# A change to a kernel

A Trainium2 kernel in raw Bass. Each change is traced through the code before it is run; then its result is given, and at the end why.

## The inputs

The reference program's inputs, by name, type and shape:

~~~text
L0_attn_x: float32 [16, 1024, 512]
L0_attn_Wq: float32 [512, 512]
L0_attn_bq: float32 [512]
L0_attn_Wk: float32 [512, 512]
L0_attn_bk: float32 [512]
L0_attn_Wv: float32 [512, 512]
L0_attn_bv: float32 [512]
L0_attn_Wo: float32 [512, 512]
L0_attn_bo: float32 [512]
L0_ffn_gate_w: float32 [8, 512]
L0_ffn_w1: float32 [8, 512, 512]
L0_ffn_b1: float32 [8, 512]
L0_ffn_w2: float32 [8, 512, 512]
L0_ffn_b2: float32 [8, 512]
~~~

## The kernel

This version passes the check below. Parts that the changes do not touch are left out, as marked.

~~~python
from contextlib import ExitStack
import numpy as np
import concourse.bass as bass
import concourse.mybir as mybir
F32 = mybir.dt.float32
F32R = mybir.dt.float32r
I32 = mybir.dt.int32
ALU = mybir.AluOpType
ACT = mybir.ActivationFunctionType
AXX = mybir.AxisListType.X
P = 128
# ... lines 12 to 17 stand in the diff
E = 8
EH = E // 2
DH = D // 2
HW = DH + EH
# ... lines 22 to 24 left out
CREDIT = 2
NBANK = 6
# ... lines 27 to 32 left out
HEADS_OF_PASSES = [(g, j) for a in range(2) for h in range(2) for g in (2 * a, 2 * a + 1) for j in (2 * h, 2 * h + 1)]
NUM_ROWS = [((2 * a + col // 2) * HPG + 2 * h + col % 2) * HD + e for h in range(2) for a in range(2)
            for col in range(HPG) for e in range(HD)]
def scores_of(c):
    return [("S", (c, j)) for j in range(HPG)]
# ... lines 38 to 60 left out
USES = ring_uses()
BANK = {u: n % NBANK for n, u in enumerate(USES)}
# ... lines 63 to 69 left out
def uses_of(parts):
    if parts == ("attn",):
        return ring_uses_alone()
    return [u for u in USES if u[0] != "SKIP" and part_of(*u) in parts]
def per_bank(parts):
# ... lines 75 to 82 stand in the diff
        return self.parts == ("attn",)
    def bank(self, u):
        return BANK_ALONE[u] if self.alone() else BANK[u]
    def lin(self, k, off, c=0):
        return self.i * (2 * k) + (k * off + c)
    def before(self, k):
        return self.base[k] if isinstance(self.i, int) else self.i * (2 * per_bank(ALL)[k]) + self.base[k]
    def use(self, u):
        k = self.bank(u)
        rank = sum(self.bank(v) == k for v in uses_of(self.parts)[:uses_of(self.parts).index(u)])
        n = self.base[k] + rank
        return n if isinstance(self.i, int) else self.i * (2 * per_bank(ALL)[k]) + n
    def claimed(self, u):
        return self.use(u) + CREDIT
    def freed(self, u):
        return self.use(u) + (1 + CREDIT)
    def filled(self, u):
        return self.use(u) + 1
def banks_of(*kinds):
    return sorted({BANK[u] for u in USES if u[0] in kinds})
class Sem:
    def __init__(self, handle, credit=0):
        self.handle, self.credit = handle, credit
    def at(self, n):
        n = n + self.credit
        assert not isinstance(n, int) or n > 0, "a wait that holds from the start"
        return n
CHOOSE_STEPS, SHIFTED, Z_LINKS = 19, 2, 6
def attention(nc, ctx, io, n_blocks, keepers, capacity):
    z_all, ident, ones, keep, any_kept = (keepers[n] for n in ("z_all", "ident", "ones", "keep", "any_kept"))
    x_t = io["x"].rearrange("(n p) d -> n p d", p=P)
# ... lines 114 to 120 stand in the diff
    def ps(name, shape):
        return ctx.enter_context(nc.psum_tensor(name, shape, F32))[:]
    def sem(name, credit=0):
        return Sem(ctx.enter_context(nc.semaphore(name)), credit)
# ... lines 125 to 133 left out
    q_div = sb("q_div", [P, 2, KD, BT])
    k_t = sb("k_t", [P, 2, KD, BT])
    k_sum = sb("k_sum", [P, KD, BT])
    k_carry = sb("k_carry", [P, KD])
    e_tmp = sb("e_tmp", [P, 2, BT])
# ... lines 139 to 145 stand in the diff
    res = sb("res", [P, 2, D])
    den = sb("den", [P, BT // 2])
# ... lines 148 to 154 stand in the diff
    head_cols = sb("head_cols", [P, 2, HD])
    spread = sb("spread", [P, 2, P], F32R)
    bias = sb("bias", [P, 2, KD])
# ... lines 158 to 176 left out
    count = sb("count", [P, 6, E])
    top_prob = sb("top_prob", [P, 8 * TPB])
    z_a = sb("z_a", [P, TPB, E])
    z_b = sb("z_b", [P, TPB, E])
    neg_half = sb("neg_half", [P, TPB])
# ... lines 182 to 188 stand in the diff
        return ap.to_broadcast([ap.shape[0], ap.shape[1], n])
    def repeat(ap, n):
        return ap.unsqueeze(1).to_broadcast([ap.shape[0], n, ap.shape[1]])
    stages = {"wk_t": k_t[:, 0], "wq_t": q_raw, "wv_t": v_tok, "wo_t": k_t[:, 1], "wo": q_div[:, 0]}
    split_of = {"wk_t": w_k, "wq_t": w_q, "wv_t": w_v, "wo_t": w_o}
    BY_COLUMNS = ("wk_t", "wq_t")
    SPLITS = [(name, g) for g in range(KD) for name in BY_COLUMNS] + [("wv_t", None), ("wo_t", None)]
    LOADS = SPLITS[:-2] + [("wo", None)] + SPLITS[-2:]
    w_load = {(name, g): sem(f"load_{name}{'' if g is None else g}") for name, g in LOADS}
    ready = {name: sem(f"ready_{name}") for name in split_of}
    col_load, row_load, ident_set, const_set = (sem("col_load"), sem("row_load"), sem("ident_set"),
# ... lines 200 to 206 stand in the diff
    gate_columns = {"wv_t": lambda ap: ap[:, :, :, DH:HW],
                    "wo_t": lambda ap: ap.rearrange("p k h w -> p (k h) w")[:, :, DH:HW]}
    def weights(name, g):
        stage, w = stages[name], split_of[name]
        if name in BY_COLUMNS:
            cols = slice(g * P, (g + 1) * P)
# ... lines 213 to 228 left out
    def split_high(act, name, g=None):
        act.wait_ge(w_load[name, g].handle, 16)
        stage, parts = weights(name, g)
        act.activation(parts[0], stage, ACT.Copy).then_inc(high_split.handle, 1)
    def split_low(dve, name, g=None):
        dve.wait_ge(high_split.handle, SPLITS.index((name, g)) + 1)
        stage, parts = weights(name, g)
# ... lines 236 to 249 left out
    def set_from_constants(dve):
        dve.wait_ge(const_set.handle, CONSTS)
        rows = row_of_group.rearrange("p (s h j) -> p s h j", s=2, h=2)
# ... lines 253 to 264 left out
        dve.tensor_copy(g_sum, num_ps[:, 1, 0:E]).then_inc(ready["wo_t"].handle, 1)
        dve.tensor_copy(g_bo, num_ps[:, 1, E:2 * E]).then_inc(ready["wo_t"].handle, 1)
# ... lines 267 to 274 left out
    def sum_columns(pe):
        pe.wait_ge(bias_set.handle, BIASES)
        pe.wait_ge(const_set.handle, CONSTS)
        for f in range(KD):
            mm = pe.matmul(num_ps[:, 1, 0:2 * E], ones, gates[:, f, :], start=f == 0, stop=f == KD - 1)
        mm.then_inc(gate_sums.handle, 1)
# ... lines 281 to 284 left out
        pool.affine_select(out=ident, in_=ident, compare_op=ALU.not_equal, fill=1.0, base=0,
                           pattern=[[-1, P]], channel_multiplier=1).then_inc(ident_set.handle, 1)
    def set_constants(pool):
        n = [2]
        def link(ins):
            ins.then_inc(const_set.handle, 1)
# ... lines 291 to 299 stand in the diff
        link(pool.affine_select(out=head_of_row, in_=head_of_row, compare_op=ALU.is_ge, fill=0.0, base=HD - 1,
                                pattern=[[HD, HPG]], channel_multiplier=-1))
        link(pool.memset(head_cols, 0.0))
# ... lines 303 to 308 left out
        for g in range(KD):
            link(pool.affine_select(out=row_of_group, in_=row_of_group, compare_op=ALU.not_equal, fill=1.0,
                                    base=-g * HD, pattern=[[-1, 2 * 2 * HPG]], channel_multiplier=1))
# ... lines 312 to 314 left out
    full = [sem(f"ring_full{k}") for k in range(NBANK)]
    free = [sem(f"ring_free{k}", CREDIT) for k in range(NBANK)]
    x_load = [sem(f"x_load{c}") for c in range(TPB)]
    xf_load, rows_out, rows_load = sem("xf_load"), sem("rows_out"), sem("rows_load")
    res_load = [sem(f"res_load{n}") for n in range(2)]
    stored = [sem(f"stored{n}", 16) for n in range(2)]
    x_stat, x_aggr, x_var, x_rstd, x_centred, x_normed = (sem("x_stat"), sem("x_aggr"), sem("x_var"),
                                                          sem("x_rstd"), sem("x_centred"), sem("x_normed"))
# ... lines 323 to 329 stand in the diff
    o_hi, o_lo, res_bias = sem("o_hi"), sem("o_lo", CREDIT), sem("res_bias")
    x1_stat, x1_aggr = sem("x1_stat", CREDIT), sem("x1_aggr")
    gx_link, gx_done, z_link, z_done = sem("gx_link"), sem("gx_done", CREDIT), sem("z_link"), sem("z_done", CREDIT)
    waited = {e.engine: sem(f"waited_{n}") for n, e in enumerate((nc.sync, nc.vector, nc.gpsimd))}
# ... lines 334 to 336 left out
    base_m1 = [int(k < TPB) for k in range(NBANK)]
    base_0 = [a + b for a, b in zip(base_m1, per_bank(("proj", "turn")))]
    def base_at(t):
        return [a + b * t for a, b in zip(base_0, per_bank(ALL))]
# ... lines 341 to 363 stand in the diff
    z_rstd, z_last = sem("z_rstd"), sem("z_last")
    scratch = (den, rden_high.bitcast(F32))
    PARTS = [(0, 8), (8, 16), (16, 24), (24, n_blocks - 3), (n_blocks - 3, n_blocks - 1), (n_blocks - 1, n_blocks)]
    def part_begun(t):
        return [m for m, (a, b) in enumerate(PARTS[:4]) if b == t]
# ... lines 369 to 374 left out
    def _(sp):
# ... lines 376 to 390 left out
        def spread_moments(st):
# ... lines 392 to 397 left out
            rows = moments_dram[a % 2].rearrange("(o p) c s -> o (p c s)", o=1).to_broadcast([P, P * TPB * 2])
            sp.dma_start(x_rows.rearrange("q p c s -> q (p c s)"), rows).then_inc(rows_load.handle, 16)
        def send_keys(b, c):
            if (b, c) not in KEY_TILES:
                return
            n = KEY_TILES.index((b, c))
            sp.wait_ge(keys_turned.handle, n + 1)
            if n > 1:
                sp.wait_ge(keys_in[n % 2].handle, 16 * HPG * (n // 2))
            sp.dma_start(keys_dram[n % 2], k_turned).then_inc(keys_out.handle, 16)
        def fetch_keys(b, c):
            if (b, c) not in KEY_TILES:
                return
            n = KEY_TILES.index((b, c))
# ... lines 412 to 418 stand in the diff
                             ).then_inc(keys_in[n % 2].handle, 16)
        def load_res(st, off, c):
            if not (off == 0 and c < 2 and isinstance(st.i, int)):
                sp.wait_ge(stored[c % 2].handle, stored[c % 2].at(st.lin(TPB // 2 * 16, off, c // 2 * 16)))
                sp.sem_inc(waited[sp.engine].handle, 1)
                sp.wait_ge(x1_stat.handle, x1_stat.at(st.lin(TPB, off, c - 1)))
# ... lines 425 to 427 left out
        def store(st, c):
            u = ("O", (c, 1))
            sp.wait_ge(free[st.bank(u)].handle, st.freed(u))
# ... lines 431 to 433 left out
        def body(st):
# ... lines 435 to 447 left out
            for c in range(TPB):
                last = c == TPB - 1
                nxt = (t + 1, 0) if last else (t, c + 1)
                if c == 0 and not st.alone():
# ... lines 452 to 455 left out
                    if st.has("turn"):
                        load_features(st)
                if c == 1 and not st.alone():
                    send_keys(t, 2)
                if not st.has("proj") and c:
# ... lines 461 to 472 stand in the diff
                    send_keys(t + 1, 0)
                    fetch_keys(t + 1, 0)
                if last and t == n_blocks - 2:
                    send_keys(t + 1, 1)
                    fetch_keys(t + 1, 1)
# ... lines 478 to 483 left out
        for s in stored:
            sp.wait_ge(s.handle, s.at(n_blocks * TPB // 2 * 16))
            sp.sem_inc(waited[sp.engine].handle, 1)
    @block.tensor
    def _(pe):
        def turn_first(c):
            pe.wait_ge(free[c].handle, free[c].at(0))
            pe.wait_ge(x_normed.handle, x_normed.at(c + 1))
            for k in range(KD):
                mm = pe.transpose(ring[:, c, k * P:(k + 1) * P], x_tok[:, c, k * P:(k + 1) * P], ident)
            mm.then_inc(full[c].handle, 1)
        def project(st, kind, g):
# ... lines 496 to 500 left out
            for k in range(KD):
                for a, b in ((0, 0), (0, 1), (1, 0)):
                    mm = pe.matmul(bank, w[a][:, k, g * P:(g + 1) * P], xt[b][:, k, :],
# ... lines 504 to 506 left out
        def two_halves(st, kind, c, rows, w):
            for h in range(2):
# ... lines 509 to 515 left out
                for k, a, b in terms:
                    if st.alone() and a == 1 and n == 2 * KD:
                        pe.wait_ge(o_lo.handle, o_lo.at(st.lin(TPB, st.off, c + 1)))
                    mm = pe.matmul(bank[:, 0:HW], rows[a](k), w[b][:, k, h, :],
# ... lines 520 to 522 left out
        def chunks(st, c, *places):
            for kind, j in chunks_of(c, *places):
                name = f"w{kind.lower()}_t"
                if name in BY_COLUMNS and not st.has("attn"):
                    pe.wait_ge(ready[name].handle, j + 1)
                elif j == 0 and not st.has("attn"):
                    pe.wait_ge(ready[name].handle, READY[name])
                if kind != "V":
                    project(st, kind, j)
                else:
                    two_halves(st, "V", j, [lambda k, h=h: xt[h][:, k, j * P:(j + 1) * P] for h in range(2)], w_v)
        def denominators(st):
# ... lines 535 to 537 left out
            pe.wait_ge(prod.handle, prod.at(st.lin(KD, st.off + 1, KD)))
            for g in range(KD):
                for s in range(2):
                    mm = pe.matmul(bank[g * HD:(g + 1) * HD, 0:BT // 2], head_cols[:, s],
                                   k_sum[:, g, s * BT // 2:(s + 1) * BT // 2], start=s == 0, stop=s == 1,
                                   tile_position=(0, g * HD))
            mm.then_inc(full[st.bank(u)].handle, 1)
        def spread_reciprocals(st):
            pe.wait_ge(rden_parts.handle, rden_parts.at(st.lin(1, st.off + 1, 1)))
            for g in range(KD):
                pe.wait_ge(free[BANK[("R", g)]].handle, st.claimed(("R", g)))
            for s in range(2):
                for g in range(KD):
                    k, rows = BANK[("R", g)], slice(g * HD, (g + 1) * HD)
                    mm = pe.matmul(ring[:, k, s * BT // 2:(s + 1) * BT // 2], spread[rows, s], rden[rows],
                                   start=True, stop=True, skip_group_check=True, tile_position=(g * HD, 0))
# ... lines 554 to 605 stand in the diff
                for c in range(TPB):
                    turn_first(c)
                return
            for c in range(TPB):
                last = c == TPB - 1
                if proj:
                    if c == 0 and not attn:
                        for k in range(TPB):
# ... lines 614 to 629 stand in the diff
                    sum_columns(pe)
                if c == 2 and proj:
                    denominators(st)
                if not last and attn:
                    scores(st, st.off, c + 1)
                if last and proj:
                    scores(st, st.off + 1, 0)
                if proj:
                    chunks(st, c, 2, 3)
# ... lines 639 to 649 stand in the diff
        run(pe, body)
        for m in range(len(PARTS)):
            pe.wait_ge(chosen.handle, chosen.at((m + 1) * CHOOSE_STEPS - 1))
            mm = pe.matmul(ring[:, 0, 0:E], ones, count[:, m], start=m == 0, stop=m == len(PARTS) - 1)
        mm.then_inc(counted.handle, 1)
    @block.scalar
    def _(act):
        def relu_exp(st, kind, g):
            u, m = (kind, g), kind == "K"
            act.wait_ge(full[st.bank(u)].handle, st.filled(u))
            bank = ring[:, st.bank(u)]
            if g:
                act.wait_ge(free[BANK[(kind, g - 1)]].handle, st.freed((kind, g - 1)))
            else:
                for k in banks_of(kind):
                    act.wait_ge(free[k].handle, free[k].at(st.before(k)))
# ... lines 666 to 669 left out
        def split_first_high(c):
            act.wait_ge(full[c].handle, full[c].at(1))
            act.activation(xt[0][:, :, c * P:(c + 1) * P], ring[:, c].rearrange("p (k t) -> p k t", k=KD),
                           ACT.Copy).then_inc(xt_hi.handle, 1)
        def split_x_high(st, c):
            act.wait_ge(full[BANK[("V", (c, 1))]].handle, st.filled(("V", (c, 1))))
# ... lines 676 to 684 stand in the diff
        def chunks(st, c, *places):
            for kind, j in chunks_of(c, *places):
                if kind != "V":
                    relu_exp(st, kind, j)
        def body(st):
            attn, proj, turns = (st.has(p) for p in ALL)
            if not attn and not proj:
                for c in range(TPB):
                    split_first_high(c)
# ... lines 694 to 699 stand in the diff
                if last and turns:
                    split_x_high(st, 0)
                    split_x_high(st, 1)
# ... lines 703 to 713 stand in the diff
                    act.wait_ge(full[st.bank(u)].handle, st.filled(u))
                    for m in part_begun(st.off - 1):
                        act.wait_ge(chosen.handle, (m + 1) * CHOOSE_STEPS)
# ... lines 717 to 723 stand in the diff
                if proj:
                    chunks(st, c, 2, 3)
                if last and turns:
# ... lines 727 to 730 left out
        def split_first():
            for name, g in SPLITS[1:2 * KD]:
                split_high(act, name, g)
            act.wait_ge(bias_set.handle, BIASES)
        load_biases(act)
        split_high(act, "wk_t", 0)
        run(act, body, split_first)
        exponential(act, 5)
    @block.vector
    def _(dve):
# ... lines 741 to 747 stand in the diff
            dve.wait_ge(full[st.bank(u)].handle, st.filled(u))
            bank = ring[:, st.bank(u)]
            dve.wait_ge(phi_exp.handle, phi_exp.at(st.lin(2 * KD, st.off + 1, phi_index(kind, g) + 1)))
            par = (st.off + 1) % 2
            out = k_t[:, par, g] if m else q_raw[:, g]
            dve.scalar_tensor_tensor(out, bank, bias[:, m, g:g + 1], e_tmp[:, m], ALU.add, ALU.max).then_inc(free[st.bank(u)].handle, 1)
        def key_sums(st, g):
            par = (st.off + 1) % 2
            out = k_t[:, par, g]
            n = st.lin(KD, st.off + 1, g + 1)
            dve.wait_ge(free[BANK[("K", g)]].handle, st.freed(("K", g)))
            start = 0.0 if par == 0 else k_carry[:, g:g + 1]
            dve.tensor_tensor_scan(k_sum[:, g], out, out, start, ALU.add, ALU.max).then_inc(k_scan.handle, 1)
# ... lines 761 to 770 left out
        def chunks(st, c, *places):
            for kind, j in chunks_of(c, *places):
                if kind == "V":
                    values(st, j)
                else:
                    phi(st, kind, j)
                if kind == "K":
                    key_sums(st, j)
        def turn_keys(b, c):
            if (b, c) not in KEY_TILES:
                return
            n = KEY_TILES.index((b, c))
            if n:
                dve.wait_ge(keys_out.handle, 16 * n)
            dve.transpose(k_turned.rearrange("p j (g b) -> p g j b", g=KD),
                          k_t[:, b % 2, :, c * P:(c + 1) * P].rearrange("p g (j a) -> p g j a", j=HPG)
                          ).then_inc(keys_turned.handle, 1)
# ... lines 788 to 798 left out
        def split_first_low(c):
            dve.wait_ge(xt_hi.handle, xt_hi.at(c + 1))
            t = slice(c * P, (c + 1) * P)
            dve.tensor_tensor(xt[1][:, :, t], ring[:, c].rearrange("p (k t) -> p k t", k=KD),
                              xt[0].bitcast(F32)[:, :, t], ALU.subtract).then_inc(free[c].handle, 1)
# ... lines 804 to 808 left out
        def moments(st, tiles):
            a = st.off + 2
            for c in tiles:
                dve.wait_ge(x_load[c].handle, x_load[c].at(st.lin(16, a, 16)))
                dve.bn_stats(stats[:, c], x_tok[:, c]).then_inc(x_stat.handle, 1)
            if tiles[0] == 0:
                dve.wait_ge(gx_done.handle, gx_done.at(st.lin(1, a - 1)))
            for c in tiles:
# ... lines 817 to 827 stand in the diff
        def residual(st, c):
            if c == 0:
                dve.wait_ge(z_done.handle, z_done.at(st.lin(1, st.off)))
            dve.wait_ge(res_bias.handle, res_bias.at(st.lin(TPB, st.off, c + 1)))
            for h in range(2):
                u = ("O", (c, h))
                dve.wait_ge(full[st.bank(u)].handle, st.filled(u))
                bank = ring[:, st.bank(u)]
                cols = slice(h * DH, (h + 1) * DH)
                dve.tensor_tensor(res[:, c % 2, cols], bank[:, 0:DH], res[:, c % 2, cols], ALU.add)
                dve.tensor_tensor(gate_o[:, c, h * EH:(h + 1) * EH], bank[:, DH:HW],
                                             g_bo[:, h * EH:(h + 1) * EH], ALU.add).then_inc(free[st.bank(u)].handle, 1)
        def residual_moments(st, c):
            dve.wait_ge(free[st.bank(("O", (c, 1)))].handle, st.freed(("O", (c, 1))))
            dve.bn_stats(stats1[:, c], res[:, c % 2]).then_inc(x1_stat.handle, 1)
            dve.wait_ge(x1_stat.handle, x1_stat.at(st.lin(TPB, st.off, c + 1)))
# ... lines 844 to 928 left out
        def body(st):
# ... lines 930 to 938 left out
            for c in range(TPB):
                last = c == TPB - 1
# ... lines 941 to 943 left out
                if c < 2 and attn and proj:
                    turn_keys(st.off, c + 1)
                if last and proj:
                    divide(st)
# ... lines 948 to 960 stand in the diff
                if c == 2 and proj:
# ... lines 962 to 977 stand in the diff
                    turn_keys(st.off + 1, 1)
                if c == 2 and proj:
                    dve.wait_ge(rden_hi.handle, rden_hi.at(st.lin(1, st.off + 1, 1)))
                    dve.scalar_tensor_tensor(rden, rden_high.bitcast(F32), lo_rows, den,
                                             ALU.mult, ALU.add).then_inc(rden_parts.handle, 1)
# ... lines 983 to 989 left out
                if proj:
                    chunks(st, c, 2, 3)
                if last and turns:
                    split_x_low(st, 3)
                if last and not attn:
                    split_low(dve, "wo_t")
# ... lines 996 to 1003 stand in the diff
                    for m in part_begun(st.off - 1):
                        choose(m, range(6, 13))
                if last and proj:
# ... lines 1007 to 1027 left out
    def _(pool):
# ... lines 1029 to 1048 left out
        def linked(s, st, off, per):
            n = [0]
            def link(ins):
                n[0] += 1
                ins.then_inc(s.handle, 1)
                pool.wait_ge(s.handle, s.at(st.lin(per, off, n[0])))
            return link
        def gate_in(st):
            b = (st.off + 1) % 2
            link = linked(gx_link, st, st.off + 1, 3)
# ... lines 1059 to 1070 left out
        def logits(st):
            b = st.off % 2
            link = linked(z_link, st, st.off, Z_LINKS)
# ... lines 1074 to 1090 left out
        def chunks(st, c, *places):
            for use in chunks_of(c, *places):
                if use in PRODUCTS:
                    products(st, use[1])
        def body(st):
# ... lines 1096 to 1099 left out
            for c in range(TPB):
                last = c == TPB - 1
# ... lines 1102 to 1125 left out
def experts(nc, io, n_blocks, keepers):
    wts, keep, any_kept, moments, ident = (keepers[n] for n in ("z_all", "keep", "any_kept", "moments", "ident"))
    out_b = io["out"].rearrange("(n c p) d -> n p c d", c=TPB, p=P)
    with ExitStack() as ctx:
        def sb(name, shape, dt=F32):
            return ctx.enter_context(nc.sbuf_tensor(name, shape, dt))[:]
        def sem(name, credit=0):
            return Sem(ctx.enter_context(nc.semaphore(name)), credit)
# ... lines 1134 to 1144 left out
        pt = ctx.enter_context(nc.psum_tensor("e_pt", [P, TPB, 512], F32))[:]
        ph = ctx.enter_context(nc.psum_tensor("e_ph", [P, 2, 512], F32))[:]
        py = ctx.enter_context(nc.psum_tensor("e_py", [P, 2, 512], F32))[:]
# ... lines 1148 to 1168 left out
        def _(sp):
            def body(i):
                sp.wait_ge(out_store.handle, out_store.at(i * 16))
                sp.sem_inc(passed[sp.engine].handle, 1)
                sp.dma_start(acc, out_b[i, :, :, :]).then_inc(x1_load.handle, 16)
                def load(n, uses, e, idx):
                    sp.wait_ge(y_added.handle, y_added.at((idx - 1) * TPB))
                    sp.sem_inc(passed[sp.engine].handle, 1)
                    for dst, src in ((w1[:, n], io["w1_t"]), (w2[:, n], io["w2_t"])):
                        sp.dma_start(dst, src[e, :, :].rearrange("(k p) d -> p k d", p=P)
                                     ).then_inc(w_load[n].handle, 16)
                    with nc.allow_non_contiguous_dma("a column of biases"):
                        sp.dma_start(b1[:, n], io["b1"][e, :].rearrange("(k p) -> p k", p=P)
                                     ).then_inc(w_load[n].handle, 16)
                    sp.dma_start(b2[:, n], io["b2"][bass.ds(e, 1), :].to_broadcast([P, D])
                                 ).then_inc(w_load[n].handle, 16)
                over_experts(sp, i, load)
                sp.wait_ge(y_added.handle, y_added.at((i + 1) * (E * TPB)))
                sp.sem_inc(passed[sp.engine].handle, 1)
                sp.dma_start(out_b[i, :, :, :], acc).then_inc(out_store.handle, 16)
# ... lines 1189 to 1194 left out
        def _(dve):
            def body(i):
                tiles = bass.ds(i * TPB, TPB)
                dve.wait_ge(x1_load.handle, x1_load.at((i + 1) * 16))
                dve.sem_inc(passed[dve.engine].handle, 1)
                dve.tensor_copy(mom, moments[:, tiles, :]).then_inc(copied.handle, 1)
                dve.tensor_tensor(wt, wts[:, tiles, :], keep.unsqueeze(1).to_broadcast([P, TPB, E]),
                                               ALU.mult).then_inc(copied.handle, 1)
                dve.wait_ge(copied.handle, copied.at((i + 1) * 2))
                dve.sem_inc(passed[dve.engine].handle, 1)
                for c in range(TPB):
                    dve.tensor_scalar(norm[:, c], acc[:, c], mom[:, c, 0:1], mom[:, c, 1:2],
                                                   ALU.subtract, ALU.mult).then_inc(normed.handle, 1)
                def add(n, uses, e, idx):
                    for c in range(TPB):
                        m = idx * TPB + c
                        dve.wait_ge(y_full.handle, y_full.at(m + 1))
                        dve.sem_inc(passed[dve.engine].handle, 1)
                        dve.wait_ge(y_added.handle, y_added.at(m))
                        dve.sem_inc(passed[dve.engine].handle, 1)
                        dve.tensor_tensor(y_b, py[:, c % 2], b2[:, n], ALU.add).then_inc(y_bias.handle, 1)
                        dve.wait_ge(y_bias.handle, y_bias.at(m + 1))
                        dve.sem_inc(passed[dve.engine].handle, 1)
                        dve.scalar_tensor_tensor(acc[:, c], y_b, wt[:, c, bass.ds(e, 1)], acc[:, c],
                                                               ALU.mult, ALU.add).then_inc(y_added.handle, 1)
                over_experts(dve, i, add)
# ... lines 1221 to 1223 left out
        def _(pe):
            def body(i):
                for c in range(TPB):
# ... lines 1227 to 1229 left out
                    for k in range(KD):
                        mm = pe.transpose(pt[:, c, k * P:(k + 1) * P], norm[:, c, k * P:(k + 1) * P], ident)
                    mm.then_inc(turned.handle, 1)
                def expert(n, uses, e, idx):
                    for g in range(KD):
# ... lines 1235 to 1238 left out
                        for k in range(KD):
                            mm = pe.matmul(ph[:, g % 2], w1[:, n, k, g * P:(g + 1) * P], xt[:, k],
# ... lines 1241 to 1253 left out
            def body(i):
                for c in range(TPB):
                    act.wait_ge(turned.handle, turned.at(i * TPB + c + 1))
                    act.activation(xt[:, :, c * P:(c + 1) * P],
                                                    pt[:, c].rearrange("p (k t) -> p k t", k=KD), ACT.Copy).then_inc(turned_out.handle, 1)
                def hidden(n, uses, e, idx):
                    for g in range(KD):
                        act.wait_ge(h_full.handle, h_full.at(idx * KD + g + 1))
                        act.activation(hid[:, g], ph[:, g % 2], ACT.Silu, bias=b1[:, n, g:g + 1]).then_inc(h_out.handle, 1)
                over_experts(act, i, hidden)
# ... lines 1264 to 1268 left out
        def sb(name, shape, dt=F32):
            return keep.enter_context(nc.sbuf_tensor(name, shape, dt))[:]
# ... lines 1271 to 1297 left out
~~~

## The check

Each version is built for the chip and then run in the instruction-level simulator with its race detector on. The run must end, and the outputs must be finite and agree with the reference within bounds. A version can fail by a data race, a semaphore race, a deadlock, NaN or inf, wrong values, a read of memory that it has not written, or a refusal by the build. The simulator fills memory that was never written with NaN and refuses most reads of bytes that still belong to an earlier tile. The race detector takes semaphore waits and drains, with what follows from them, as order. Queue order serves between TensorE's matmuls and transposes, except in the row-tile case below; on another engine it does not order a compute instruction's write after an earlier compute instruction's read, whatever the distance. It also counts as data races, when nothing orders them, two engines on one PSUM bank and 32-partition quadrant, reads included; two matmuls from different row tiles of one tiling mode into one bank and quadrant; and two Pool instructions in which different Q7 cores both read or both write the same 16 partitions, the cores being counted from each operand's start partition. A wait on an engine's compute instruction covers its earlier compute instructions. Most reads of SBUF or PSUM bytes last written under another tensor's name are refused, padding included.

## Change 1, to the kernel above

~~~diff
--- before.py
+++ after.py
@@ -12,6 +12,7 @@
 HEADS, HD = 16, 32
 D = HEADS * HD
 KD = D // P
+HT = P // 2
 HPG = P // HD
 TPB = 4
 BT = TPB * P
@@ -75,8 +76,8 @@
     return [sum(BANK[u] == k for u in uses_of(parts)) for k in range(NBANK)]
 ALL = ("attn", "proj", "turn")
 class Step:
-    def __init__(self, i, off, parts, base):
-        self.i, self.off, self.parts, self.base = i, off, parts, base
+    def __init__(self, i, off, parts, base, prev=None):
+        self.i, self.off, self.parts, self.base, self.prev = i, off, parts, base, prev
     def has(self, part):
         return part in self.parts
     def alone(self):
@@ -114,7 +115,7 @@
     x_feat = io["x_t"].rearrange("(k p) t -> p k t", p=P)
     moments_dram = nc.dram_tensor("moments_rows", (2, P, TPB, 2), F32, kind="Internal").ap()
     keys_dram = nc.dram_tensor("keys_turned", (2, P, TPB, P), F32, kind="Internal").ap()
-    KEY_TILES = [(b, c) for b in range(n_blocks) for c in range(TPB) if b % 2 == 0 or c < TPB - 1]
+    KEY_TILES = [(b, c) for b in range(n_blocks) for c in range(TPB)]
     out_t = io["out"].rearrange("(n p) d -> n p d", p=P)
     def sb(name, shape, dt=F32):
         return ctx.enter_context(nc.sbuf_tensor(name, shape, dt))[:]
@@ -139,7 +140,7 @@
     v_tok = sb("v_tok", [P, TPB, D])
     k_turned = sb("k_turned", [P, HPG, P])
     k_tok = sb("k_tok", [P, 2, HPG, KD, HD])
-    s_mask = sb("s_mask", [P, HPG, KD, P])
+    s_mask = sb("s_mask", [P, HPG, KD, HT])
     kv_diag = sb("kv_diag", [P, KD, P])
     kv_sum = sb("kv_sum", [P, KD, HD])
     o_t = [sb(f"o_{h}", [P, KD, P], F32R) for h in ("hi", "lo")]
@@ -148,7 +149,8 @@
     rden_high = sb("rden_high", [P, BT // 2], F32R)
     rden = sb("rden", [P, BT // 2], F32R)
     lo_rows = sb("lo_rows", [P, 1])
-    causal = sb("causal", [P, P])
+    causal = sb("causal", [P, HT])
+    apart_kept = sb("apart_kept", [P, 2, P])
     head_of_row = sb("head_of_row", [P, HPG])
     row_of_group = sb("row_of_group", [P, 2 * 2 * HPG])
     lo_half = sb("lo_half", [P, 2])
@@ -182,7 +184,8 @@
     ring = ps("ring", [P, NBANK, 512])
     num_ps = ps("num_ps", [P, 2, 512])
     num = num_ps[:, :, 0:2 * P]
-    kv_ps = num_ps[:, 0, 2 * P:2 * P + KD * HD]
+    kv_ps = [num_ps[:, n, 2 * P:2 * P + KD * HD] for n in range(2)]
+    apart = num_ps[:, :, 3 * P:4 * P]
     o_wide = [o.rearrange("p (h g) t -> p h (g t)", h=2) for o in o_t]
     def over(ap, n):
         ap = ap if len(ap.shape) == 3 else ap.unsqueeze(2)
@@ -200,7 +203,7 @@
                                                 sem("const_set"))
     bias_set, high_split, gate_sums, gate_split = (sem("bias_set"), sem("high_split"), sem("gate_sums"),
                                                    sem("gate_split"))
-    COLS, ROWS, BIASES, CONSTS = 4 * 16, 2 * 16, 3, 19 + E
+    COLS, ROWS, BIASES, CONSTS = 4 * 16, 2 * 16, 3, 21 + E
     READY = {"wv_t": 2, "wo_t": 4}
     def halves(ap):
         return ap.rearrange("p k h w -> p (k h) w")[:, :, 0:DH]
@@ -291,9 +294,13 @@
             n[0] += 1
             pool.wait_ge(const_set.handle, n[0])
         link(pool.memset(ones, 1.0))
-        link(pool.memset(causal, 1.0))
-        link(pool.affine_select(out=causal, in_=causal, compare_op=ALU.is_ge, fill=0.0, base=0,
+        square = s_mask.rearrange("p j g t -> p (j g t)")[:, 0:P]
+        link(pool.memset(square, 1.0))
+        link(pool.affine_select(out=square, in_=square, compare_op=ALU.is_ge, fill=0.0, base=0,
                                 pattern=[[1, P]], channel_multiplier=-1))
+        for s in range(2):
+            half = slice(s * HT, (s + 1) * HT)
+            link(pool.tensor_copy(causal[half], square[half, half]))
         link(pool.memset(head_of_row, 1.0))
         link(pool.affine_select(out=head_of_row, in_=head_of_row, compare_op=ALU.is_ge, fill=0.0, base=0,
                                 pattern=[[-HD, HPG]], channel_multiplier=1))
@@ -323,7 +330,7 @@
     xt_hi, xt_lo, phi_relu, phi_exp = sem("xt_hi"), sem("xt_lo"), sem("phi_relu"), sem("phi_exp")
     k_scan, k_carried, prod = sem("k_scan"), sem("k_carried"), sem("prod")
     den_rec, rden_hi, rden_parts = sem("den_rec"), sem("rden_hi"), sem("rden_parts")
-    summed = sem("summed")
+    kv_added, summed, moved, joined = sem("kv_added"), sem("summed"), sem("moved"), sem("joined")
     keys_turned, keys_out = sem("keys_turned"), sem("keys_out")
     keys_in = [sem(f"keys_in{n}") for n in range(2)]
     kv_summed, kv_kept = sem("kv_summed"), sem("kv_kept")
@@ -341,23 +348,32 @@
     def run(eng, body, after_first=lambda: None):
         body(Step(0, -2, ("turn",), [0] * NBANK))
         after_first()
-        body(Step(0, -1, ("proj", "turn"), base_m1))
+        st = Step(0, -1, ("proj", "turn"), base_m1)
+        body(st)
         for t in range(n_blocks - 2):
-            body(Step(0, t, ALL, base_at(t)))
+            st = Step(0, t, ALL, base_at(t), st)
+            body(st)
         t = n_blocks - 2
-        body(Step(0, t, ("attn", "proj"), base_at(t)))
-        body(Step(0, t + 1, ("attn",), [a + b for a, b in zip(base_at(t), per_bank(("attn", "proj")))]))
-    def kv_before(st, c, each=1):
-        par = st.off % 2
-        per = 2 * TPB - 1
-        return st.i * (per * each) + (st.off // 2 * per + TPB * par + c) * each
-    def first_tile(st, c):
-        return st.off % 2 == 0 and c == 0
-    def last_tile(st, c):
-        return st.off % 2 == 1 and c == TPB - 1
-    def num_at(g, j):
+        st = Step(0, t, ("attn", "proj"), base_at(t), st)
+        body(st)
+        body(Step(0, t + 1, ("attn",), [a + b for a, b in zip(base_at(t), per_bank(("attn", "proj")))], st))
+    def kv_before(off, c, s):
+        return off // 2 * (4 * TPB - 1) + 2 * (TPB * (off % 2) + c) + s
+    def first_of_pair(off, c, s):
+        return off % 2 == 0 and c == 0 and s == 0
+    def last_of_pair(off, c, s):
+        return off % 2 == 1 and c == TPB - 1 and s == 1
+    def tile_after(off, c):
+        return (off, c + 1) if c < TPB - 1 else (off + 1, 0)
+    def starts_late(off, c):
+        return off == 0 and c == 0
+    def num_at(g, j, s):
         rows = (2 * (g % 2) + j % 2) * HD
-        return num_ps[rows:rows + HD, j // 2, g // 2 * P:(g // 2 + 1) * P], rows
+        first = g // 2 * P + s * HT
+        return num_ps[rows:rows + HD, j // 2, first:first + HT], rows
+    def apart_at(g, j, s):
+        rows = (2 * (g % 2) + j % 2) * HD
+        return apart[rows:rows + HD, s, g // 2 * HT:(g // 2 + 1) * HT], rows
     def phi_index(kind, g):
         return PHIS.index((kind, g))
     chosen, exp_done, counted = sem("chosen"), sem("exp_done"), sem("counted")
@@ -412,7 +428,7 @@
             sp.wait_ge(keys_out.handle, 16 * (n + 1))
             if n > 1:
                 before, tile = KEY_TILES[n - 2]
-                sp.wait_ge(summed.handle, TPB * before + tile + 1)
+                sp.wait_ge(summed.handle, 2 * (TPB * before + tile + 1))
             heads = keys_dram[n % 2].rearrange("(i a) j x -> j a i x", i=HPG)
             for j in range(HPG):
                 sp.dma_start(k_tok[j * HD:(j + 1) * HD, n % 2].rearrange("a i g b -> a i (g b)"), heads[j]
@@ -461,12 +477,12 @@
                     store(st, c - 1)
                 if not last or st.has("proj"):
                     load_res(st, *nxt)
-                if c == 0 and st.alone():
-                    send_keys(t, 2)
-                    fetch_keys(t, 2)
+                if c < 2 and st.alone():
+                    send_keys(t, c + 2)
+                    fetch_keys(t, c + 2)
                 if c == 1 and not st.alone():
                     fetch_keys(t, 2)
-                if c == 2:
+                if c == 2 and st.has("proj"):
                     send_keys(t, 3)
                     fetch_keys(t, 3)
                 if last and st.has("proj"):
@@ -554,52 +570,79 @@
                     if s == 1:
                         mm.then_inc(full[k].handle, 1)
         def scores(st, off, c):
-            par, t = off % 2, slice(c * P, (c + 1) * P)
+            par = off % 2
             for u in scores_of(c):
                 pe.wait_ge(free[st.bank(u)].handle, st.claimed(u))
             for g in range(KD):
                 if c == 0:
                     pe.wait_ge(free[BANK[("R", g)]].handle, st.freed(("R", g)))
-                for j, u in enumerate(scores_of(c)):
-                    rows = slice(j * HD, (j + 1) * HD)
-                    mm = pe.matmul(ring[:, st.bank(u), g * P:(g + 1) * P], k_t[rows, par, g, t], q_div[rows, par, g, t],
-                                   start=True, stop=True, skip_group_check=True, tile_position=(j * HD, 0))
-                    if g == KD - 1:
-                        mm.then_inc(full[st.bank(u)].handle, 1)
-        def from_state(st, c):
-            pe.wait_ge(o_lo.handle, o_lo.at(st.lin(TPB, st.off, c)))
-            if first_tile(st, c):
+                for s in range(2):
+                    t = slice(c * P + s * HT, c * P + (s + 1) * HT)
+                    for j, u in enumerate(scores_of(c)):
+                        rows = slice(j * HD, (j + 1) * HD)
+                        mm = pe.matmul(ring[s * HT:(s + 1) * HT, st.bank(u), g * HT:(g + 1) * HT],
+                                       k_t[rows, par, g, t], q_div[rows, par, g, t], start=True, stop=True,
+                                       skip_group_check=True, tile_position=(j * HD, s * HT))
+                        if g == KD - 1 and s == 1:
+                            mm.then_inc(full[st.bank(u)].handle, 1)
+        def from_state(off, c, s):
+            n = kv_before(off, c, s)
+            if first_of_pair(off, c, s):
                 return
-            pe.wait_ge(kv_kept.handle, kv_kept.at(kv_before(st, c, HPG)))
+            pe.wait_ge(kv_kept.handle, kv_kept.at(HPG * n))
+            begins = (0, 1) if s == 0 else (1,) if first_of_pair(off, c, 0) else ()
             for g, j in HEADS_OF_PASSES:
-                rows = slice(j // 2 * 2 * HD, (j // 2 + 1) * 2 * HD)
-                out, col = num_at(g, j)
-                pe.matmul(out, kv_diag[rows, g, j * HD:(j + 1) * HD],
-                          q_div[rows, st.off % 2, g, c * P:(c + 1) * P],
-                          start=g < 2, stop=False, skip_group_check=True, tile_position=(j // 2 * 2 * HD, col))
+                r = j // 2
+                rows, t = slice(r * HT, (r + 1) * HT), slice(c * P + s * HT, c * P + (s + 1) * HT)
+                out, col = num_at(g, j, s)
+                pe.matmul(out, kv_diag[rows, g, j * HD:(j + 1) * HD], q_div[rows, off % 2, g, t],
+                          start=r in begins and g < 2, stop=r != s, skip_group_check=True, tile_position=(r * HT, col))
+        def add_state(off, c, s):
+            if last_of_pair(off, c, s):
+                return
+            n = KEY_TILES.index((off, c))
+            pe.wait_ge(keys_in[n % 2].handle, 16 * HPG * (n // 2 + 1))
+            rows = slice(s * HT, (s + 1) * HT)
+            for g in range(KD):
+                for j in range(HPG):
+                    cols = slice((g * HPG + j) * HD, (g * HPG + j + 1) * HD)
+                    mm = pe.matmul(kv_ps[s][j * HD:(j + 1) * HD, g * HD:(g + 1) * HD], k_tok[rows, n % 2, j, g],
+                                   v_tok[rows, c, cols], start=first_of_pair(off, c, s) and g == 0, stop=True,
+                                   skip_group_check=True, tile_position=(s * HT, j * HD))
+            if s == 0:
+                mm.then_inc(kv_added.handle, 1)
         def from_tile(st, c):
             for u in scores_of(c):
                 if c:
                     pe.wait_ge(free[st.bank(u)].handle, st.freed(u))
                 else:
                     pe.wait_ge(free[BANK[u]].handle, st.before(BANK[u]) + CREDIT)
-            for g, j in HEADS_OF_PASSES:
-                head = (g * HPG + j) * HD
-                out, col = num_at(g, j)
-                mm = pe.matmul(out, v_tok[:, c, head:head + HD], s_mask[:, j, g], start=first_tile(st, c) and g < 2,
-                               stop=g >= 2, skip_group_check=True, tile_position=(0, col))
-            mm.then_inc(summed.handle, 1)
-        def add_state(st, c):
-            if last_tile(st, c):
-                return
-            n = KEY_TILES.index((st.off, c))
-            pe.wait_ge(keys_in[n % 2].handle, 16 * HPG * (n // 2 + 1))
-            for g in range(KD):
-                for j in range(HPG):
-                    cols = slice((g * HPG + j) * HD, (g * HPG + j + 1) * HD)
-                    pe.matmul(kv_ps[j * HD:(j + 1) * HD, g * HD:(g + 1) * HD], k_tok[:, n % 2, j, g], v_tok[:, c, cols],
-                                   start=first_tile(st, c) and g == 0, stop=g == KD - 1, skip_group_check=True,
-                                   tile_position=(0, j * HD))
+            for four in range(0, HEADS, HPG):
+                for s in range(2):
+                    rows = slice(s * HT, (s + 1) * HT)
+                    for g, j in HEADS_OF_PASSES[four:four + HPG]:
+                        head = (g * HPG + j) * HD
+                        out, col = num_at(g, j, s) if j // 2 == s else apart_at(g, j, s)
+                        mm = pe.matmul(out, v_tok[rows, c, head:head + HD], s_mask[rows, j, g], start=False, stop=True,
+                                       skip_group_check=True, tile_position=(s * HT, col))
+                    if four == HEADS - HPG:
+                        mm.then_inc(summed.handle, 1)
+        def early_half(st, off, c):
+            pe.wait_ge(o_lo.handle, o_lo.at(TPB * off + c))
+            if c == 0:
+                before = st if off > st.off else st.prev
+                for h in range(2):
+                    u = ("V", (0, h))
+                    pe.wait_ge(free[BANK[u]].handle, before.freed(u))
+            from_state(off, c, 0)
+            add_state(off, c, 0)
+        def late_half(st, c):
+            if c == 0:
+                for k in banks_of("V"):
+                    pe.wait_ge(free[k].handle, free[k].at(st.before(k)))
+            from_state(st.off, c, 1)
+            add_state(st.off, c, 1)
+            from_tile(st, c)
         def body(st):
             attn, proj, turns = (st.has(p) for p in ALL)
             if not attn and not proj:
@@ -614,16 +657,14 @@
                             pe.wait_ge(free[k].handle, free[k].at(1))
                     elif c == 0:
                         pe.wait_ge(xt_lo.handle, xt_lo.at(TPB * (st.off + 1)))
-                    chunks(st, c, 0, 1)
+                    chunks(st, c, 0)
+                    if attn and starts_late(st.off, c):
+                        early_half(st, st.off, c)
+                    chunks(st, c, 1)
                 if attn:
                     if c == 0 and st.off == 0:
                         pe.wait_ge(ready["wo_t"].handle, READY["wo_t"])
-                    if c == 0:
-                        for k in banks_of("V"):
-                            pe.wait_ge(free[k].handle, free[k].at(st.before(k)))
-                    from_state(st, c)
-                    add_state(st, c)
-                    from_tile(st, c)
+                    late_half(st, c)
                 if c == 1 and not attn:
                     sum_gates(pe, (0, 1))
                 if c == 2 and not attn:
@@ -639,11 +680,15 @@
                 if c == 1 and not attn:
                     sum_gates(pe, (2, 3))
                 if attn:
+                    if st.alone() and not last:
+                        early_half(st, st.off, c + 1)
                     if st.alone():
                         pe.wait_ge(o_hi.handle, o_hi.at(st.lin(TPB, st.off, c + 1)))
                     else:
                         pe.wait_ge(o_lo.handle, o_lo.at(st.lin(TPB, st.off, c + 1)))
                     two_halves(st, "O", c, [lambda k, h=h: o_t[h][:, k, :] for h in range(2)], w_o)
+                    if not st.alone():
+                        early_half(st, *tile_after(st.off, c))
                 if c == 2 and proj:
                     spread_reciprocals(st)
         pe.wait_ge(ident_set.handle, 1)
@@ -676,9 +721,9 @@
             act.wait_ge(x_normed.handle, x_normed.at(TPB * (st.off + 2) + c + 1))
             t = slice(c * P, (c + 1) * P)
             act.activation(xt[0][:, :, t], x_in[:, :, t], ACT.Copy).then_inc(xt_hi.handle, 1)
-        def keep_state(st, c):
-            if not last_tile(st, c):
-                act.wait_ge(kv_summed.handle, kv_summed.at(kv_before(st, c) + 1))
+        def keep_state(off, c, s):
+            if not last_of_pair(off, c, s):
+                act.wait_ge(kv_summed.handle, kv_summed.at(kv_before(off, c, s) + 1))
                 for j in range(HPG):
                     rows = slice(j * HD, (j + 1) * HD)
                     act.activation(kv_diag[rows, :, rows], kv_sum[rows], ACT.Copy).then_inc(kv_kept.handle, 1)
@@ -694,6 +739,8 @@
                 return
             for c in range(TPB):
                 last = c == TPB - 1
+                if attn and not starts_late(st.off, c):
+                    keep_state(st.off, c, 0)
                 if c == 0 and proj:
                     for m in part_begun(st.off - 1):
                         exponential(act, m)
@@ -703,11 +750,16 @@
                 if c == 1 and not attn:
                     split_high(act, "wv_t")
                 if proj:
-                    chunks(st, c, 0, 1)
+                    chunks(st, c, 0)
+                    if attn and starts_late(st.off, c):
+                        keep_state(st.off, c, 0)
+                    chunks(st, c, 1)
                 if c == 1 and st.alone():
                     exponential(act, 4)
                 if attn:
-                    act.wait_ge(summed.handle, summed.at(st.lin(TPB, st.off, c + 1)))
+                    act.wait_ge(summed.handle, summed.at(2 * st.lin(TPB, st.off, c + 1)))
+                    act.activation(apart_kept, apart, ACT.Copy).then_inc(moved.handle, 1)
+                    act.wait_ge(joined.handle, joined.at(st.lin(TPB, st.off, c + 1)))
                     act.activation(o_wide[0], num, ACT.Copy).then_inc(o_hi.handle, 1)
                 if c == 2 and proj:
                     u = ("DEN", 0)
@@ -717,7 +769,7 @@
                     act.activation(den, ring[:, st.bank(u), 0:BT // 2], ACT.Copy,
                                    bias=DEN_EPS).then_inc(free[st.bank(u)].handle, 1)
                 if attn:
-                    keep_state(st, c)
+                    keep_state(st.off, c, 1)
                 if c == 2 and proj:
                     act.wait_ge(den_rec.handle, den_rec.at(st.lin(1, st.off + 1, 1)))
                     act.activation(rden_high, den, ACT.Copy).then_inc(rden_hi.handle, 1)
@@ -741,7 +793,7 @@
         def mask_scores(st, c):
             for j, u in enumerate(scores_of(c)):
                 dve.wait_ge(full[st.bank(u)].handle, st.filled(u))
-                dve.tensor_tensor(s_mask[:, j], ring[:, st.bank(u)].rearrange("p (g t) -> p g t", g=KD),
+                dve.tensor_tensor(s_mask[:, j], ring[:, st.bank(u), 0:KD * HT].rearrange("p (g t) -> p g t", g=KD),
                                   repeat(causal, KD), ALU.mult).then_inc(free[st.bank(u)].handle, 1)
         def phi(st, kind, g):
             u, m = (kind, g), kind == "K"
@@ -817,11 +869,20 @@
                 dve.wait_ge(x_stat.handle, x_stat.at(st.lin(TPB, a, c + 1)))
                 dve.sem_inc(waited[dve.engine].handle, 1)
                 dve.bn_aggr(mv0[:, a % 2, c], stats[:, c]).then_inc(x_aggr.handle, 1)
-        def sum_state(st, c):
-            if last_tile(st, c):
+        def join_halves(st, c):
+            dve.wait_ge(moved.handle, moved.at(st.lin(TPB, st.off, c + 1)))
+            flat = num_ps.rearrange("p n f -> p (n f)")[:, HT:HT + 2 * (2 * P * 2 - HT)]
+            sums = flat.rearrange("p (n f) -> p n f", n=2)[:, :, 0:2 * P].rearrange(
+                "p n (g t) -> p n g t", t=P)[:, :, :, 0:HT]
+            rest = apart_kept.rearrange("p n (g t) -> p n g t", t=HT)[:, ::-1]
+            dve.tensor_tensor(sums, sums, rest, ALU.add).then_inc(joined.handle, 1)
+        def sum_state(off, c, s):
+            if last_of_pair(off, c, s):
                 return
-            new = kv_ps.rearrange("p (g e) -> p g e", g=KD)
-            if first_tile(st, c):
+            if s == 0:
+                dve.wait_ge(kv_added.handle, kv_added.at(TPB * off + c + 1))
+            new = kv_ps[s].rearrange("p (g e) -> p g e", g=KD)
+            if first_of_pair(off, c, s):
                 dve.tensor_copy(kv_sum, new).then_inc(kv_summed.handle, 1)
             else:
                 dve.tensor_tensor(kv_sum, new, kv_sum, ALU.add).then_inc(kv_summed.handle, 1)
@@ -948,13 +1009,16 @@
                 if last and attn and proj:
                     residual_moments(st, 2)
                 if proj:
-                    chunks(st, c, 0, 1)
+                    chunks(st, c, 0)
+                    if attn and starts_late(st.off, c):
+                        sum_state(st.off, c, 0)
+                    chunks(st, c, 1)
                 if c == 0 and not attn:
                     moments(st, range(TPB))
                 if last and turns:
                     split_x_low(st, 0)
                     split_x_low(st, 1)
-                if c == 2 and attn:
+                if c == 2 and attn and proj:
                     turn_keys(st.off, 3)
                 if last and proj:
                     turn_keys(st.off + 1, 0)
@@ -962,16 +1026,18 @@
                     for m in part_begun(st.off - 1):
                         choose(m, range(17, CHOOSE_STEPS))
                 if attn:
+                    dve.wait_ge(summed.handle, summed.at(2 * st.lin(TPB, st.off, c + 1)))
+                    sum_state(st.off, c, 1)
+                    join_halves(st, c)
                     dve.wait_ge(o_hi.handle, o_hi.at(st.lin(TPB, st.off, c + 1)))
                     dve.tensor_tensor(o_wide[1], num, o_wide[0].bitcast(F32), ALU.subtract).then_inc(o_lo.handle, 1)
-                    sum_state(st, c)
                 if c == 2 and proj:
                     dve.wait_ge(free[BANK[("DEN", 0)]].handle, st.freed(("DEN", 0)))
                     dve.reciprocal(den, den).then_inc(den_rec.handle, 1)
                 if not last and attn:
                     mask_scores(st, c + 1)
-                if c == 0 and st.alone():
-                    turn_keys(st.off, 2)
+                if c < 2 and st.alone():
+                    turn_keys(st.off, c + 2)
                 if last and proj:
                     mask_scores(st, 0)
                 if last and st.off == n_blocks - 2:
@@ -996,8 +1062,12 @@
                     set_gates(dve)
                 if st.alone() and last:
                     choose(4, range(13, 17))
+                if st.alone() and not last:
+                    sum_state(st.off, c + 1, 0)
                 if attn:
                     residual(st, c)
+                    if proj:
+                        sum_state(*tile_after(st.off, c), 0)
                     if c != 2 or not proj:
                         residual_moments(st, c)
                 if c == 0 and proj:
~~~

### Trace

1. Inventory in diff order, no judgement yet.
- `HT = 64`, and `Step` gains `prev`.
- `KEY_TILES` now holds every tile.
- `s_mask` becomes [128,4,4,64], `causal` becomes [128,64], and `apart_kept` [128,2,128] is new.
- `kv_ps` becomes two views, columns 256..383 of bank 0 and of bank 1 of `num_ps`. `apart` is columns 384..511 of both banks.
- `CONSTS` goes from 19+E to 21+E, with the causal build routed through `square`.
- Semaphores `kv_added`, `moved` and `joined` are new. `summed` counts two per tile.
- `kv_before`, `first_of_pair`, `num_at` and `apart_at` index halves.
- SP: the `fetch_keys` wait is doubled, and tiles 2 and 3 of the lone block are sent.
- PE: scores, state and tile matmuls are split by 64 rows, with `early_half` and `late_half`.
- ACT: copies `apart`, waits `joined`, and calls `keep_state` twice per tile.
- DVE: `join_halves`, and `sum_state` twice per tile.

2. Constants. Memset and select stay two links, and two `tensor_copy` links are added, so +2 matches 21+E. `causal[64:128]` reads `square[64:128, 64:128]`, on the same partitions. Both halves are written before any reader passes `const_set`. This closes.

3. Scores. Key rows `j*HD` form row tile j and write the bank of use (c,j), one bank per j. Column tile `s*HT` writes partitions s*64..s*64+63, columns g*64..g*64+63. The mask reads columns 0..255 of all 128 partitions, all of them written. `full` is incremented once per bank, at g=3, s=1. Row tiles stay in separate banks, so no row-tile conflict arises.

4. Do row tiles meet in `num_ps`? `from_state` uses row tile j//2 and writes bank j//2. `add_state` uses row tile s and writes `kv_ps[s]`, bank s. `from_tile` uses row tile s and writes `num_at` when j//2==s (bank s), else `apart_at`, also bank s. Row tile 0 only touches bank 0 and row tile 1 only bank 1.

5. Written bits on a middle tile, say off 0, c 1. In `from_state(s=0)`, `begins=(0,1)`, and the g<2 heads cover all four quadrants of both banks, so every bit is cleared there. `kv_ps[0]`, half 1 of `num`, `kv_ps[1]` and `apart` then overwrite at their first write. `from_tile` adds where the state wrote. As the Trainium skill's PSUM page says, a matmul without the first flag overwrites where the bit is clear. A middle tile is right.

6. The first tile, off 0, c 0. `from_state(0,0,0)` returns. `add_state(0,0,0)` starts at g=0 in each quadrant of bank 0. `from_state(0,0,1)` starts for r=1 and clears bank 1, but writes only `num_at(g,j,1)`, columns 64..127 and 192..255. `from_tile` with s=0 and j=2,3 goes to `apart_at(g,j,0)`. Who writes `num_at(g,j,0)` for j=2,3, that is bank 1, columns 0..63 and 128..191? No matmul of this tile does.

7. Does the join read those columns? `flat` begins at 64 and is cut into two pieces of 448, so the pieces begin at 64 (bank 0) and 512 (bank 1, column 0). `sums` is then bank 0 columns 64..127 and 192..255, and bank 1 columns 0..63 and 128..191. It adds `apart_kept` with n reversed, which is the right partner. So on the first tile the second piece takes whatever bank 1 held. The printed writer is `sum_columns`, columns 0..15; the rest of the gate phase is left out. At off 2, c 0 the same columns hold the numerators of off 1, c 3. This is an error in value at least, and possibly a read of unwritten bytes at off 0.

8. Neighbours on ACT and DVE after `summed`. For off 0, c 0 both wait for 2. ACT: `act.wait_ge(summed.handle, summed.at(2 * ...))`, then `act.activation(apart_kept, apart, ACT.Copy).then_inc(moved.handle, 1)`, which reads columns 384..511 of banks 0 and 1 on all partitions. DVE: `dve.wait_ge(summed.handle, ...)`, then `sum_state(st.off, c, 1)`, whose `new = kv_ps[1]` reads columns 256..383 of bank 1 on all partitions. Does anything order the two? With s=1, `sum_state` skips `kv_added` and only increments `kv_summed`. ACT waits for `kv_summed` only in `keep_state(st.off, c, 1)`, after its copy. DVE waits for `moved` only in `join_halves`, which comes after `sum_state`. Neither read waits for the other.

9. Both are reads at different columns, but the check counts two engines on one bank and quadrant, reads included. The Trainium skill's PSUM page says the same of ScalarE read with VectorE read, disjoint columns too: it raises a collision. The pair repeats on every tile except the last of a pair, where `last_of_pair` returns.

10. The other half. At s=0 DVE waits `kv_added` and reads bank 0. PE's next `num_ps` write is `from_state(s=1)`, after `kv_kept` ≥ 4n, which follows `kv_summed`. That chain is ordered. `o_hi` waits `joined`, and `o_lo` follows `o_hi`, so those reads of `num` are ordered. The following `early_half` waits `o_lo`, after both readers.

11. Progress. On PE, `late_half` of tile c+1 needs `kv_kept` from ACT, which needs DVE's `sum_state` after `residual(c)`. That needs `full` of the O uses, which PE issues before `early_half`. No cycle shows. The credit on `o_lo` at tile 0 and the gate phase's remaining waits are left out and not judged.

12. Weighing. Two faults are found. The ACT copy of `apart` beside DVE's read of `kv_ps[1]` in bank 1 has no ordering on any schedule and occurs as soon as `summed` reaches 2. The unwritten or stale half in bank 1 is consumed later, by the join after `moved`. The first one met should be the PSUM bank conflict, reported as a data race.

Verdict before the run: it fails with a data race (chance of passing: 4 in 100).

### Result

The version failed with a data race.

~~~text
PsumBankConflict: PSUM bank conflict (core 0): PE WRITE(num_ps) and the earlier DVE READ(num_ps) both use PSUM bank 6, partitions 0-31, and nothing orders them: the earlier instruction is DVE instruction #90 and engine PE is only synchronized with DVE instructions through #88.
Prior Instruction I-35328 : DVE TensorCopy wait:S[gate_sums]>=1 out=[dt.float32r@wo_hi_set+256:[[2080, 128], [260, 8], [1, 4]]] in=[dt.float32@num_ps_set:[[1024, 128], [1, 32]]]  update:S[gate_split]++1
Current Instruction I-3058 :  PE Matmult wait:S[keys_in0]>=64 out=[dt.float32@num_ps_set+256:[[1024, 32], [1, 32]]] in=[dt.float32@v_tok_set:[[2048, 64], [1, 32]], dt.float32@k_tok_set:[[1024, 64], [1, 32]]] start_tensor_calc=True stop_tensor_calc=True tile_size=(64, 32) tile_position=(0, 0) 
  F
~~~

## Trying a fix

Bank 6 is bank 0 of `num_ps`. DVE instruction #90 reads its columns 0-31 for the gates; PE knows DVE only through #88. The PE write at column 256, waiting for `keys_in0` 64 = 16*4, is `add_state(0, 0, 0)`. The change issues it from `early_half` between chunks 0 and 1, ahead of the unmoved wait for `ready["wo_t"]`, which covered DVE's gate reads. That wait has to precede the first `num_ps` write, so it moves there. Two hidden faults are mended as well: steps 8 and 9 (`sum_state` beside ACT's copy of `apart`) by waiting for `moved` before both `sum_state` and the join; steps 6 and 7 (no state in bank 1, first halves, on a pair's first tile) by copying there instead of adding.

~~~diff
--- before.py
+++ after.py
@@ -660,9 +660,8 @@
                     chunks(st, c, 0)
                     if attn and starts_late(st.off, c):
+                        pe.wait_ge(ready["wo_t"].handle, READY["wo_t"])
                         early_half(st, st.off, c)
                     chunks(st, c, 1)
                 if attn:
-                    if c == 0 and st.off == 0:
-                        pe.wait_ge(ready["wo_t"].handle, READY["wo_t"])
                     late_half(st, c)
                 if c == 1 and not attn:
@@ -871,10 +870,13 @@
                 dve.bn_aggr(mv0[:, a % 2, c], stats[:, c]).then_inc(x_aggr.handle, 1)
         def join_halves(st, c):
-            dve.wait_ge(moved.handle, moved.at(st.lin(TPB, st.off, c + 1)))
             flat = num_ps.rearrange("p n f -> p (n f)")[:, HT:HT + 2 * (2 * P * 2 - HT)]
             sums = flat.rearrange("p (n f) -> p n f", n=2)[:, :, 0:2 * P].rearrange(
                 "p n (g t) -> p n g t", t=P)[:, :, :, 0:HT]
-            rest = apart_kept.rearrange("p n (g t) -> p n g t", t=HT)[:, ::-1]
-            dve.tensor_tensor(sums, sums, rest, ALU.add).then_inc(joined.handle, 1)
+            kept = apart_kept.rearrange("p n (g t) -> p n g t", t=HT)
+            if first_of_pair(st.off, c, 0):
+                dve.tensor_tensor(sums[:, 0], sums[:, 0], kept[:, 1], ALU.add)
+                dve.tensor_copy(sums[:, 1], kept[:, 0]).then_inc(joined.handle, 1)
+            else:
+                dve.tensor_tensor(sums, sums, kept[:, ::-1], ALU.add).then_inc(joined.handle, 1)
         def sum_state(off, c, s):
             if last_of_pair(off, c, s):
@@ -1027,5 +1029,5 @@
                         choose(m, range(17, CHOOSE_STEPS))
                 if attn:
-                    dve.wait_ge(summed.handle, summed.at(2 * st.lin(TPB, st.off, c + 1)))
+                    dve.wait_ge(moved.handle, moved.at(st.lin(TPB, st.off, c + 1)))
                     sum_state(st.off, c, 1)
                     join_halves(st, c)
~~~

PE now waits for the gate reads before its first state write; they belong to the step before and need nothing from the later chunk, so no cycle is expected. `moved` follows `summed`, and `joined` follows `sum_state`, so ACT and DVE alternate on both banks. The copy fills the half that no matmul wrote and leaves one `joined` increment per tile. The remaining risk is a further hidden conflict or a wait in left-out lines. Chance of passing: 77 in 100.

The patched version passed the check.

The run confirms the three mends together; none was tested alone, and the patched version was not run on a chip. It cures the reported fault by order before PE's first state write. The change's halves stay. What it gives up is an overlap: `sum_state(st.off, c, 1)` now starts only after ACT's copy. `set_gates(dve)` stands under the printed `if last and not attn:`, so its reads do belong to a step before; that they need nothing from the later chunk rested on left-out lines of its body, and the run ended without a deadlock.

## Why change 1 failed

The rule is in the check: two engines on one bank and quadrant must be ordered, different columns included. In the passing kernel the `wo_t` wait stood before `from_state` and `add_state`, and protected the gate reads. The Trainium skill's PSUM page says a TensorE write colliding with a VectorE read raises an error on trn2 and mostly spoils the read. On a chip the fault shows only if the two overlap in time.

The trace in hindsight. The forecast was right, but by a cause that the run did not report. Steps 8 and 9 decided it with ACT's copy beside DVE's read of `kv_ps[1]`. The message names PE and DVE in the other bank, earlier.

Step 8, "ACT waits for `kv_summed` only in `keep_state(st.off, c, 1)`": `keep_state(st.off, c, 0)` waits too, though for a count one lower, so that pair stays unordered.

Step 12, "The first one met should be the PSUM bank conflict", meant at `summed` 2: the conflict met comes in `add_state(0, 0, 0)`, before `summed` moves.

Step 11 set the gate phase aside as left out, although the `ready["wo_t"]` wait below `early_half` is printed. Its order also does not hold for the lone block: there PE issues `early_half` before the O uses, and DVE runs `sum_state(st.off, c + 1, 0)` before `residual(st, c)`.

No run reported the ACT and DVE pair or the unwritten half of steps 6 and 7 by itself. By the code both are faults, and the patched version has neither.

To carry over. When a change hoists PSUM writes to an earlier place in a loop body, list the waits between the old and new places and ask which accesses of other engines to the same bank and quadrant they covered, those of the setup at the first trip included.
